# A change to a kernel

A Trainium2 kernel in raw Bass. Each change is traced through the code before it is run; then its result is given, and at the end why.

## The inputs

From the reference program:

~~~python
kernel_name = 'mk_decoder_preln_d1_seqx_r8_3be545'
~~~

The reference program's inputs, by name, type and shape:

~~~text
x: float32 [4, 256, 256]
itok_BxS_13_99985: int32 [4, 256]
ctx_2048: float32 [4, 256, 256]
L0_attn_W_attn: float32 [256, 768]
L0_attn_W_proj: float32 [256, 256]
L0_attn_lambda_q1: float32 [256]
L0_attn_lambda_k1: float32 [256]
L0_attn_lambda_q2: float32 [256]
L0_attn_lambda_k2: float32 [256]
L0_ffn_router_w: float32 [256, 8]
L0_ffn_w1: float32 [8, 256, 1024]
L0_ffn_w2: float32 [8, 512, 256]
L0_ffn_w_gate: float32 [256, 1024]
L0_ffn_w_up: float32 [256, 1024]
L0_ffn_w_down: float32 [1024, 256]
~~~

## The kernel

This version passes the check below. Parts that the changes do not touch are left out, as marked.

~~~python
from contextlib import ExitStack
import numpy as np
import concourse.bass as bass
from concourse import mybir
F32 = mybir.dt.float32
BF16 = mybir.dt.bfloat16
I32 = mybir.dt.int32
U32 = mybir.dt.uint32
ALU = mybir.AluOpType
ACT = mybir.ActivationFunctionType
AXX = mybir.AxisListType.X
P = 128
B, S, D = 4, 256, 256
T = B * S
TT = T // P
TB = S // P
HALF = T // 2
TH = HALF // P
KD = D // P
H = 16
HD = D // H
HP = 32
Q4 = 4
NQ = H // Q4
LAMBDA_INIT = 0.2
SCALE = float(HD // 2) ** -0.5
EPS = 1e-5
Q_PARTS = (0, 0, 1, 0, 2, 1)
K_PARTS = (0, 1, 0, 2, 0, 1)
NT = len(Q_PARTS)
KS_ROWS = NT * HD
KA_ROWS = KS_ROWS + 3
XE = 4
VOCAB = 12500
PER_X = VOCAB // XE
E = 8
INTER = 512
SHARED = 1024
NM = (T * 2 + E * (P - 1)) // P
MAGIC = float(0x5F3759DF)
HEADS_IN_SLOT = (2, 2, 1, 1, 2, 1, 1, 1)
HEADS_AT_END = (3, 2)
WARM_UP = 3
def decoder_layer(nc, x, ids, ctxT, w_qk, w_v, w_proj, lam_vecs, router_w, w1, w2, w_gate, w_up, w_down,
                  ident_c, coef_c, iota_c, before_c, tiles_c, out):
    with ExitStack() as ctx:
        def sb(name, shape, dt=F32):
            return ctx.enter_context(nc.sbuf_tensor(name, shape, dt))
        def sem(name):
            return ctx.enter_context(nc.semaphore(name))
# ... lines 51 to 70 left out
        big = sb("big", [P, 24576])
        qst = big[:, 0:8192].bitcast(BF16).rearrange("p (h t) -> p h t", h=H)
        kst = big[:, 8192:16384].bitcast(BF16).rearrange("p (h t) -> p h t", h=H)
        vall = big[:, 16384:18432].rearrange("p (t h d) -> p t h d", t=TT, h=H)
        vaug = big[:, 18432:19456].rearrange("p (t h d) -> p t h d", t=TB, h=H)
        pt = big[:, 19456:21504].rearrange("p (s n) -> p s n", s=2)
        osb = big[:, 21504:22528].rearrange("p (q t) -> p q t", q=NQ)
        onn = big[:, 22528:23040].rearrange("p (t h d) -> p t h d", t=TB, h=H)
        onT = big[:, 23040:23552].rearrange("p (t k n) -> p t k n", t=TB, k=KD)
        rcp = sb("rcp", [P, TB, Q4])
        mid = sb("mid", [P, 6144])
        parts = mid[:, :].bitcast(BF16).rearrange("p (w j b t) -> p w j b t", w=2, j=3, b=2)
        rmax = sb("rmax", [P, TB, H])
        nmf = sb("nmf", [2 * H, 2, P])
        nmp = sb("nmp", [2 * H, 3, P], BF16)
        ct = sb("ct", [P, XE, KD, D])
        moe = sb("moe", [P, 3584])
        xmask = moe[:, 0:2048].bitcast(BF16).rearrange("p (e t) -> p e t", e=XE)
# ... lines 89 to 93 left out
        idb = moe[:, 2048:3072].bitcast(I32)
        zrow = sb("zrow", [P, D])
        before = sb("before", [P, P])
        beforeb = sb("beforeb", [P, P], BF16)
        onesb = sb("onesb", [P, P], BF16)
        tiles = sb("tiles", [1, NM, E - 1])
        tge = sb("tge", [1, NM, E - 1])
        eidf = sb("eidf", [1, NM])
        eid = sb("eid", [1, NM], I32)
        chosen = sb("chosen", [P, TT, E], BF16)
        cnt = sb("cnt", [P, 6, E])
# ... lines 105 to 111 left out
        pm = mid[:, 5120:6144].rearrange("p (s t) -> p s t", s=2)
        msg = pm
        rw = sb("rw", [P, KD, E])
        iota = sb("iota", [P, E])
        lg = sb("lg", [P, TT, E])
        mx8 = sb("mx8", [P, TT, 8])
        ix8 = sb("ix8", [P, TT, 8], U32)
        ixf = sb("ixf", [P, TT, 2])
        oh = sb("oh", [P, 2, TT, E])
        gw = sb("gw", [P, 4, TT])
        W1S, W2S, W2O = KD * 2 * INTER, INTER // P * D, E * KD * 2 * INTER
        w1v = big[:, 0:W2O].rearrange("p (e k f) -> p e k f", e=E, k=KD)
        w2v = big[:, W2O:W2O + E * W2S].rearrange("p (e k n) -> p e k n", e=E, k=INTER // P)
        gat = big[:, 0:2 * TT * D].rearrange("p (r t d) -> p r t d", r=2, t=TT)
        ps_s = [ctx.enter_context(nc.psum_tensor(f"ps_s{i}", [P, 512], F32)) for i in range(2)]
        ps_t = [ctx.enter_context(nc.psum_tensor(f"ps_t{i}", [P, 1024], F32)) for i in range(2)]
        ps_o = ctx.enter_context(nc.psum_tensor("ps_o", [P, 512], F32))
        ps_m = ctx.enter_context(nc.psum_tensor("ps_m", [P, 512], F32))
        qk_dram = nc.dram_tensor("qk_parts", (2, 3, KD, P, T), BF16, kind="Internal").ap()
        xp_dram = nc.dram_tensor("routed_rows", (NM * P, D), F32, kind="Internal").ap()
        yp_dram = nc.dram_tensor("routed_out", (NM * P, D), F32, kind="Internal").ap()
        mx_dram = nc.dram_tensor("mx_parts", (3, TB, H, P), BF16, kind="Internal").ap()
        ld_x = [sem(f"ld_x{i}") for i in range(2)]
        ld_c = sem("ld_c")
        ld_ids = sem("ld_ids")
        ld_ident = sem("ld_ident")
        ld_wqk = sem("ld_wqk")
        ld_wv = sem("ld_wv")
        ld_wp = sem("ld_wp")
        ld_ct = sem("ld_ct")
        ld_rw = sem("ld_rw")
        s_const = sem("s_const")
        dve_step = sem("dve_step")
        act_step = sem("act_step")
        coef_ok = sem("coef_ok")
        lam_dot = sem("lam_dot")
        lam_exp = sem("lam_exp")
        h_ready = sem("h_ready")
        hT_ps = sem("hT_ps")
        hT_sb = sem("hT_sb")
        qk_ps = sem("qk_ps")
        qk_f = sem("qk_f")
        qk_h = sem("qk_h")
        qk_t = sem("qk_t")
        qk_l = sem("qk_l")
        qk_out = [sem(f"qk_out{i}") for i in range(2)]
        qk_in = [sem(f"qk_in{i}") for i in range(2)]
        v_ps = sem("v_ps")
        v_sb = sem("v_sb")
        s_ready = sem("s_ready")
        s_used = sem("s_used")
        rm_T = sem("rm_T")
        nm_ready = sem("nm_ready")
        aug_out = sem("aug_out")
        aug_in = sem("aug_in")
        t_ready = sem("t_ready")
        p_ready = sem("p_ready")
        pv_done = sem("pv_done")
        o_evac = sem("o_evac")
        ot_ready = sem("ot_ready")
        bt_ready = sem("bt_ready")
        onT_ok = sem("onT_ok")
        nm_read = sem("nm_read")
        on_ready = sem("on_ready")
        pr_ready = sem("pr_ready")
# ... lines 177 to 197 left out
        ld_we = sem("ld_we")
        zr_ok = sem("zr_ok")
        zr_out = sem("zr_out")
        scat = sem("scat")
        gu_ps = sem("gu_ps")
# ... lines 203 to 223 left out
        FS, FB = SHARED // P, INTER // P
        block = ctx.enter_context(nc.Block())
        class Steps:
            def __init__(self, eng, s):
                self.eng, self.s, self.n, self.off = eng, s, 0, None
            def done(self, ins):
                self.n += 1
                ins.then_inc(self.s, 1)
            def wait(self):
                self.eng.wait_ge(self.s, self.n if self.off is None else self.off + self.n)
        @block.sync
        def _(sp):
            for hf in range(2):
                sp.dma_start(xs[:, hf * TH:(hf + 1) * TH, :], x_rows[:, hf * TH:(hf + 1) * TH, :]).then_inc(ld_x[hf], 16)
            sp.dma_start(lamv[:], lam_vecs.partition_broadcast(P)).then_inc(ld_c, 16)
            sp.dma_start(coefc[:], coef_c).then_inc(ld_c, 16)
            sp.dma_start(iota[:], iota_c).then_inc(ld_c, 16)
            sp.dma_start(before[:], before_c).then_inc(ld_lt, 16)
            sp.dma_start(tiles[:], tiles_c).then_inc(ld_lt, 16)
            sp.dma_start(wp[:], w_proj).then_inc(ld_wp, 16)
            sp.dma_start(idb, ids.partition_broadcast(P)).then_inc(ld_ids, 16)
            sp.dma_start(rw[:], router_w.rearrange("(k p) e -> p k e", p=P)).then_inc(ld_rw, 16)
            for hf in range(2):
                tok = slice(hf * HALF, (hf + 1) * HALF)
                for w in range(2):
                    sp.wait_ge(qk_h, 4 * hf + 2 * w + 2)
                    sp.wait_ge(qk_l, 4 * hf + 2 * w + 2)
                    for j in range(3):
                        sp.dma_start(qk_dram[w, j, :, :, tok].rearrange("b p t -> p b t"),
                                     parts[:, w, j, :, tok]).then_inc(qk_out[hf], 16)
                sp.wait_ge(qk_out[hf], 96)
                for dst, w, of in ((qst, 0, Q_PARTS), (kst, 1, K_PARTS)):
                    for j, part in enumerate(of):
                        src = qk_dram[w, part, :, :, tok].rearrange("b (h d) t -> d (b h) t", d=HD)
                        sp.dma_start(dst[HD * j:HD * (j + 1), :, tok], src).then_inc(qk_in[hf], 16)
                if hf == 0:
                    sp.dma_start(ct[:], ctxT).then_inc(ld_ct, 16)
            sp.wait_ge(zr_ok, 1)
            sp.dma_start(xp_dram.rearrange("(n p) d -> p n d", p=P),
                         zrow[:].unsqueeze(1).broadcast_to([P, NM, D])).then_inc(zr_out, 16)
            def aug(b):
                sp.wait_ge(nm_ready, b + 1)
                sp.dma_start(mx_dram.rearrange("j t h n -> (t h) j n"), nmp[:, :, :]).then_inc(aug_out, 16)
                sp.wait_ge(aug_out, 16 * b + 16)
                for tt in range(TB):
                    sp.dma_start(qst[KS_ROWS:KA_ROWS, :, bass.ds(b * S + tt * P, P)],
                                 mx_dram[:, tt, :, :]).then_inc(aug_in, 16)
            for b in range(B):
                if b > 0:
                    sp.wait_ge(aug_in, 32 * b)
                aug(b)
            sp.wait_ge(x1_ok, B + 1)
            sp.wait_ge(mask_ok, 1)
            for o, w in enumerate((w_gate, w_up)):
                sp.dma_start(wsg[:, o, :, :], w.rearrange("(k p) f -> p k f", p=P)).then_inc(ld_ws, 16)
            sp.dma_start(wsd, w_down.rearrange("(k p) n -> p k n", p=P)).then_inc(ld_ws, 16)
            for e in range(E):
                sp.dma_start(w1v[:, e, :, :], w1[e].rearrange("(k p) f -> p k f", p=P)).then_inc(ld_we, 16)
                sp.dma_start(w2v[:, e, :, :], w2[e].rearrange("(k p) n -> p k n", p=P)).then_inc(ld_we, 16)
            def load_rows(i, par):
                sp.wait_ge(xT_ps, i + 1)
                sp.dma_start(xt[:, par, :], xp_dram[bass.ds(i * P, P), :]).then_inc(ld_xt[par], 16)
            sp.wait_ge(scat, 16 * 2 * TT)
            with sp.Fori(0, NM // 2) as j:
                for par in range(2):
                    load_rows(2 * j + par, par)
            load_rows(NM - 1, 0)
            for hf in range(2):
                sp.wait_ge(fin_ok, TH * (hf + 1))
                sp.dma_start(out_rows[:, hf * TH:(hf + 1) * TH, :], xs[:, hf * TH:(hf + 1) * TH, :]).then_inc(s_out, 16)
            sp.wait_ge(s_out, 32)
        @block.gpsimd
        def _(pool):
            pool.memset(vaug[:, :, :, :], 0.0).then_inc(pool_step, 1)
            pool.wait_ge(pool_step, 1)
            pool.memset(vaug[:, :, :, HD:HD + 1], 1.0).then_inc(s_const, 1)
            pool.wait_ge(s_const, 1)
            pool.memset(kst[KS_ROWS:KA_ROWS, :, :], 1.0).then_inc(s_const, 1)
            pool.wait_ge(s_const, 2)
            pool.memset(zrow[:], 0.0).then_inc(zr_ok, 1)
            pool.memset(onesb[:], 1.0).then_inc(lt_ok, 1)
            pool.wait_ge(ld_lt, 32)
# ... lines 306 to 311 left out
            for e in range(1, XE):
# ... lines 313 to 322 left out
                if e == XE - 1:
                    pool.tensor_copy(xmask[:, e, :], xge[:, c, :]).then_inc(mask_ok, 1)
            def vcopy(b, src):
                pool.wait_ge(pv_done, 8 * b + 2)
                pool.tensor_copy(vaug[:, :, :, 0:HD], src).then_inc(vaug_ok, 1)
            pool.wait_ge(v_sb, 4)
            pool.wait_ge(s_const, 2)
            with pool.Fori(0, B) as b:
                vcopy(b, vall[:, bass.ds(b * TB, TB), :, :])
            pool.wait_ge(mask_ok, 1)
            for n in range(2 * XE * KD):
                hf, e, fb = n // 8, (n % 8) // 2, n % 2
                pool.wait_ge(xp_pm, n + 1)
                if hf == 1:
                    pool.wait_ge(xy_ps, TH)
                pool.tensor_tensor(aT[:, n % 8, :], pm[:, n % 2, :], xmask[:, e, hf * HALF:(hf + 1) * HALF],
                                   ALU.mult).then_inc(xa_ok, 1)
            pool.wait_ge(pos_ok, 1)
            pool.wait_ge(zr_out, 16)
            for t in range(TT):
                for r in range(2):
                    pool.indirect_dma_start(out=xp_dram[:, :],
                                            out_offset=bass.IndirectOffsetOnAxis(ap=pos[:, r * TT + t:r * TT + t + 1], axis=0),
                                            in_=hn[:, t, :], in_offset=None).then_inc(scat, 16)
            def store_rows(i, par):
                pool.wait_ge(my_sb, i + 3)
                pool.dma_start(yp_dram[bass.ds(i * P, P), :], ysb[:, par, :]).then_inc(y_out[par], 16)
            with pool.Fori(0, NM // 2) as j:
                for par in range(2):
                    store_rows(2 * j + par, par)
            store_rows(NM - 1, 0)
            pool.wait_ge(y_out[0], 16 * (NM // 2 + 1))
            pool.wait_ge(y_out[1], 16 * (NM // 2))
            for t in range(TT):
                for r in range(2):
# ... lines 358 to 361 left out
        def _(act):
# ... lines 363 to 369 left out
            def evac_hT(stage, hf, banks):
                for k in range(KD):
                    n = 4 * stage + 2 * hf + k + 1
                    act.wait_ge(hT_ps, n)
                    act.activation(hT[:, k, hf * HALF:(hf + 1) * HALF], banks[k], ACT.Copy).then_inc(hT_sb, 1)
            for hf in range(2):
                evac_hT(0, hf, (ps_s[0][:], ps_s[1][:]))
                if hf == 0:
                    act.wait_ge(coef_ok, 1)
                for n in range(4 * hf, 4 * hf + 4):
# ... lines 380 to 384 left out
                    sc = coef[:, 0:1] if w == 0 else 1.0
                    act.activation(fq[:, n % 2, :], bank, ACT.Copy, scale=sc).then_inc(qk_f, 1)
                    act.activation(parts[:, w, 0, blk, hf * HALF:(hf + 1) * HALF], bank, ACT.Copy, scale=sc).then_inc(qk_h, 1)
                for i, bank in enumerate((ps_o, ps_m)):
                    t = hf * TH + 2 * i
                    act.wait_ge(v_ps, 2 * hf + i + 1)
                    act.activation(vall[:, t:t + 2, :, :], bank[:].rearrange("p (t h d) -> p t h d", t=2, h=H),
                                   ACT.Copy).then_inc(v_sb, 1)
            def weights(b, i):
                act.wait_ge(t_ready, 8 * b + i + 1)
                act.wait_ge(pv_done, 8 * b + i + 1)
                act.activation(pt[:, i % 2, :], ps_t[i % 2][:], ACT.Exp).then_inc(p_ready, 1)
            def batch(b, following):
                for i in range(2, 8):
                    weights(b, i)
                    if i % 2 == 0 or i == 7:
                        q = i // 2 - 1 if i < 7 else NQ - 1
                        act.wait_ge(pv_done, 8 * b + 2 * q + 4)
                        act.wait_ge(ot_ready, 4 * b + q + 1)
                        act.activation(osb[:, q, :], ps_o[:, 0:S], ACT.Copy).then_inc(o_evac, 1)
                if following:
                    for i in range(2):
                        weights(b + 1, i)
                act.wait_ge(bt_ready, b + 2)
                act.activation(onT.rearrange("p t k n -> p (t k n)"), ps_m[:], ACT.Copy).then_inc(onT_ok, 1)
# ... lines 410 to 415 left out
            LB = (ps_o[:], ps_m[:])
# ... lines 417 to 425 left out
            def shared_act(hf, fs):
                for f in fs:
                    m = FS * hf + f
                    act.wait_ge(gu_ps, m + 1)
                    if m >= 2:
                        act.wait_ge(ga_ok, m - 1)
                    act.activation(sg[:, m % 2, :], ps_t[m % 2][:, 0:512], ACT.Silu).then_inc(gu_sg, 1)
            def tile_in(i, par):
                act.wait_ge(xT_ps, i + 3)
                act.wait_ge(mu_ps, i + 1)
                act.activation(xtT[:, par, :], ps_o[:, 0:D], ACT.Copy).then_inc(xT_sb, 1)
            def tile_silu(i, par):
                act.wait_ge(mg_ps, i + 1)
                act.wait_ge(ma_ok, i + 1)
                act.activation(msg[:, par, :], ps_t[par][:, 0:INTER], ACT.Silu).then_inc(m_sg, 1)
            def tile_turn(i, par):
                act.wait_ge(at_ps, i + 3)
                act.wait_ge(my_ps, i + 1)
                act.activation(maT[:, par, :], ps_m[:], ACT.Copy).then_inc(at_sb, 1)
# ... lines 445 to 451 left out
            tile_silu(0, 0)
            with act.Fori(0, NM // 2) as j:
                for par in range(2):
                    i = 2 * j + par
                    tile_in(i + 1, 1 - par)
                    tile_turn(i, par)
                    tile_silu(i + 1, 1 - par)
            tile_turn(NM - 1, 0)
            shared_act(1, range(FS))
        @block.vector
        def _(dve):
            mine = Steps(dve, dve_step)
            dve.sem_inc(s_used, 2)
            def layernorm(stage, hf, arrived):
                t0 = hf * TH
                for t in range(t0, t0 + TH):
                    arrived(t)
                    mine.done(dve.bn_stats(st6[:, t, :], xs[:, t, :]))
                mine.wait()
                for t in range(t0, t0 + TH):
                    mine.done(dve.bn_aggr(mv[:, t, :], st6[:, t, :]))
                mine.wait()
                ts = slice(t0, t0 + TH)
                var, half, y, a, c = (nw[:, i, ts] for i in range(5))
                mine.done(dve.tensor_scalar(var, mv[:, ts, 1], EPS, None, ALU.add))
# ... lines 477 to 481 left out
                for _ in range(3):
# ... lines 483 to 487 left out
                    mine.wait()
                for t in range(t0, t0 + TH):
                    dve.tensor_scalar(hn[:, t, :], xs[:, t, :], mv[:, t, 0:1], nw[:, 2, t:t + 1],
                                      ALU.subtract, ALU.mult).then_inc(h_ready, 1)
            layernorm(0, 0, lambda t: dve.wait_ge(ld_x[0], 16))
            dve.wait_ge(ld_c, 48)
            for i in range(2):
                dve.tensor_tensor_reduce(lamv[:, 2 * i, :], lamv[:, 2 * i, :], lamv[:, 2 * i + 1, :], 1.0, 0.0,
                                         ALU.mult, ALU.add, lam[:, i:i + 1]).then_inc(lam_dot, 1)
            dve.wait_ge(lam_exp, 1)
            mine.done(dve.tensor_tensor(lam[:, 4:5], lam[:, 2:3], lam[:, 3:4], ALU.subtract))
            mine.wait()
            mine.done(dve.tensor_scalar(lam[:, 5:6], lam[:, 4:5], LAMBDA_INIT, None, ALU.add))
            mine.wait()
            dve.tensor_scalar(coef[:], coefc[:, 1:2], lam[:, 5:6], coefc[:, 0:1], ALU.mult, ALU.add).then_inc(coef_ok, 1)
            layernorm(0, 1, lambda t: dve.wait_ge(ld_x[1], 16))
            for hf in range(2):
                for n in range(4 * hf, 4 * hf + 4):
                    w, blk = (n % 4) // 2, n % 2
                    high, middle, low = (parts[:, w, j, blk, hf * HALF:(hf + 1) * HALF] for j in range(3))
                    dve.wait_ge(qk_f, n + 1)
                    dve.wait_ge(qk_h, n + 1)
                    dve.tensor_tensor(tq[:, n % 2, :], fq[:, n % 2, :], high, ALU.subtract).then_inc(qk_t, 1)
                    dve.wait_ge(qk_t, n + 1)
                    mine.done(dve.tensor_copy(middle, tq[:, n % 2, :]))
                    mine.wait()
                    dve.tensor_tensor(low, tq[:, n % 2, :], middle, ALU.subtract).then_inc(qk_l, 1)
            def score_max(n, h):
                dve.wait_ge(s_ready, n + 1)
                dve.tensor_reduce(rmax[:, :, h:h + 1], ps_s[h % 2][:].rearrange("p (t s) -> p t s", t=TB),
                                  AXX, ALU.max).then_inc(s_used, 1)
            def minus_max(b):
                dve.wait_ge(rm_T, b + 1)
                if not (isinstance(b, int) and b == 0):
                    dve.wait_ge(aug_out, 16 * b)
                dve.tensor_scalar(nmf[:, 0, :], ps_m[0:2 * H, 0:P], -1.0, None, ALU.mult).then_inc(nm_read, 1)
                dve.wait_ge(nm_read, b + 1)
                mine.done(dve.tensor_copy(nmp[:, 0, :], nmf[:, 0, :]))
                mine.wait()
                mine.done(dve.tensor_tensor(nmf[:, 1, :], nmf[:, 0, :], nmp[:, 0, :], ALU.subtract))
                mine.wait()
                mine.done(dve.tensor_copy(nmp[:, 1, :], nmf[:, 1, :]))
                mine.wait()
                dve.tensor_tensor(nmp[:, 2, :], nmf[:, 1, :], nmp[:, 1, :], ALU.subtract).then_inc(nm_ready, 1)
            def normalise(b, q):
                dve.wait_ge(ot_ready, 4 * b + q + 5)
                quad = ps_m[:, 0:TB * P].rearrange("p (t j c) -> p t j c", t=TB, j=Q4)
                mine.done(dve.reciprocal(rcp[:], quad[:, :, :, HD]))
                mine.wait()
                if q == 0:
                    dve.wait_ge(bt_ready, b + 1)
                dve.tensor_tensor(onn[:, :, Q4 * q:Q4 * (q + 1), :], quad[:, :, :, 0:HD],
                                  rcp[:].unsqueeze(3).broadcast_to([P, TB, Q4, HD]), ALU.mult).then_inc(on_ready, 1)
            dve.sem_inc(x1_ok, 1)
            for b in range(2):
                for h in range(H):
                    score_max(H * b + h, h)
                minus_max(b)
            def batch(b, more, tok):
                heads = iter(range(H))
                def maxima(n):
                    if more:
                        for _ in range(n):
                            h = next(heads)
                            score_max(H * b + 2 * H + h, h)
                for i in range(8):
                    maxima(HEADS_IN_SLOT[i])
                    if i in (3, 5, 7):
                        normalise(b, (i - 3) // 2)
                normalise(b, NQ - 1)
                for n in HEADS_AT_END:
                    maxima(n)
                dve.wait_ge(pr_ready, b + 1)
                dve.scalar_tensor_tensor(out=tok, in0=ps_m[:], scalar=1.0 - LAMBDA_INIT, in1=tok,
                                         op0=ALU.mult, op1=ALU.add).then_inc(x1_ok, 1)
                if more:
                    minus_max(b + 2)
            xflat = xs[:, :, :].rearrange("p t d -> p (t d)")
            def rows_of(b):
                return xflat[:, bass.ds(b * (TB * D), TB * D)]
            per = NQ + 3
            n0 = mine.n
            with dve.Fori(0, 2) as b:
                mine.off = b * per
                batch(b, True, rows_of(b))
            assert mine.n == n0 + per
            mine.off, mine.n = None, n0 + 2 * per
            layernorm(1, 0, lambda t: dve.wait_ge(x1_ok, 3))
            for b in (2, 3):
                batch(b, False, rows_of(b))
            layernorm(1, 1, lambda t: dve.wait_ge(x1_ok, B + 1))
            def add_experts(t):
                dve.wait_ge(xy_ps, t + 1)
                dve.tensor_tensor(xs[:, t, :], ps_s[t % 2][:, 0:D], xs[:, t, :], ALU.add).then_inc(x2_ok, 1)
                dve.wait_ge(x2_ok, t + 1)
            for hf in range(2):
# ... lines 584 to 590 left out
            def shared_mult(hf, fs):
                for f in fs:
                    m = FS * hf + f
                    dve.wait_ge(gu_sg, m + 1)
                    if hf == 1:
                        dve.wait_ge(gy_ps, TH)
                    dve.tensor_tensor(aT[:, f, :], ps_t[m % 2][:, 512:1024], sg[:, m % 2, :], ALU.mult).then_inc(ga_ok, 1)
            shared_mult(0, range(0, 2))
            dve.wait_ge(lg_ps, 1)
            mine.done(dve.tensor_copy(lg[:], ps_o[:, 0:TT * E].rearrange("p (t e) -> p t e", t=TT)))
            mine.wait()
            for t in range(TT):
# ... lines 603 to 610 left out
            for r in range(2):
                mine.done(dve.tensor_tensor(oh[:, r, :, :], iota[:].unsqueeze(1).broadcast_to([P, TT, E]),
                                            ixf[:, :, r:r + 1].broadcast_to([P, TT, E]), ALU.is_equal))
            mine.wait()
            dve.tensor_tensor(chosen[:], oh[:, 0, :, :], oh[:, 1, :, :], ALU.add).then_inc(ch_ok, 1)
            def shared_add(hf):
                for t in range(hf * TH, hf * TH + TH):
                    dve.wait_ge(gy_ps, t + 1)
                    dve.tensor_tensor(xs[:, t, :], ps_s[t % 2][:, 0:D], xs[:, t, :], ALU.add).then_inc(gy_ok, 1)
            shared_mult(0, range(2, 4))
            dve.wait_ge(rk_ps, 1)
# ... lines 622 to 632 left out
            mine.done(dve.tensor_tensor(starts, ends, n_f, ALU.subtract))
            mine.done(dve.tensor_tensor(tge[:], tiles[:], ends[0:1, 0:E - 1].unsqueeze(1).broadcast_to([1, NM, E - 1]), ALU.is_ge))
            mine.wait()
            mine.done(dve.scalar_tensor_tensor(out=posf[:], in0=starts.unsqueeze(1).broadcast_to([P, TT, E]),
# ... lines 637 to 657 left out
            def tile_mult(i, par):
                dve.wait_ge(m_sg, i + 1)
                dve.wait_ge(mu_ps, i + 3)
                dve.wait_ge(at_ps, i + 1)
                dve.tensor_tensor(ma[:, par, :], ps_t[par][:, 512:1024], msg[:, par, :], ALU.mult).then_inc(ma_ok, 1)
            def tile_out(i, par, stored):
                dve.wait_ge(my_ps, i + 3)
                if stored is not None:
                    dve.wait_ge(y_out[par], stored)
                dve.tensor_copy(ysb[:, par, :], ps_s[par][:, 0:D]).then_inc(my_sb, 1)
            tile_mult(0, 0)
            tile_mult(1, 1)
            tile_out(0, 0, None)
            tile_mult(2, 0)
            tile_out(1, 1, None)
            with dve.Fori(1, NM // 2) as j:
                for par in range(2):
                    i = 2 * j + par
                    tile_mult(i + 1, 1 - par)
                    tile_out(i, par, 16 * j)
            tile_out(NM - 1, 0, 16 * (NM // 2))
            shared_mult(1, range(FS))
            for hf in range(2):
                dve.wait_ge(gath[hf], 32 * TH)
                for t in range(hf * TH, hf * TH + TH):
# ... lines 683 to 689 left out
                    if hf == 0:
                        ins.then_inc(fin_ok, 1)
                    else:
                        mine.done(ins)
                        mine.wait()
            for t in range(TH, TT):
                dve.wait_ge(gy_ps, t + 1)
                dve.tensor_tensor(xs[:, t, :], ps_s[t % 2][:, 0:D], xs[:, t, :], ALU.add).then_inc(fin_ok, 1)
        @block.tensor
        def _(pe):
            def transposes(stage, hf, banks):
                for k in range(KD):
                    pe.wait_ge(h_ready, 8 * stage + TH * (hf + 1))
                    n = 4 * stage + 2 * hf + k
                    if n >= 2:
                        pe.wait_ge(hT_sb, n - 1)
                    for t in range(TH):
                        last = pe.transpose(banks[k][:, t * P:(t + 1) * P], hn[:, hf * TH + t, k * P:(k + 1) * P], ident[:])
                    last.then_inc(hT_ps, 1)
# ... lines 709 to 714 left out
            for _ in range(WARM_UP):
                pe.matmul(ps_t[0][:, 0:512], ident[:], ident[:].unsqueeze(1).broadcast_to([P, 4, P]), start=True, stop=True)
            pe.wait_ge(ld_wqk, 16)
            for hf in range(2):
                tok = slice(hf * HALF, (hf + 1) * HALF)
                transposes(0, hf, ps_s)
                pe.wait_ge(hT_sb, 2 * hf + 2)
                for n in range(4 * hf, 4 * hf + 4):
                    if hf == 1:
                        pe.wait_ge(qk_h, n - 3)
                    bank = ps_t[(n % 4) // 2][:, (n % 2) * 512:(n % 2 + 1) * 512]
                    for k in range(KD):
                        last = pe.matmul(bank, wqk[:, k, (n % 4) * P:(n % 4 + 1) * P], hT[:, k, tok],
                                         start=(k == 0), stop=(k == KD - 1))
                    last.then_inc(qk_ps, 1)
                if hf == 0:
                    pe.wait_ge(ld_wv, 16)
                for i, bank in enumerate((ps_o, ps_m)):
                    if hf == 1:
                        pe.wait_ge(v_sb, i + 1)
                    for t in range(2):
                        tt = hf * TH + 2 * i + t
                        for k in range(KD):
                            last = pe.matmul(bank[:, t * D:(t + 1) * D], hT[:, k, tt * P:(tt + 1) * P], wv[:, k, :],
                                             start=(k == 0), stop=(k == KD - 1))
                    last.then_inc(v_ps, 1)
            def scores(n, h, rows, keys):
                pe.wait_ge(s_used, n + 1)
                for tt in range(TB):
                    last = pe.matmul(ps_s[h % 2][:, tt * S:(tt + 1) * S], rows(h, tt), keys(h), start=True, stop=True)
                last.then_inc(s_ready, 1)
            def rows_of(b):
                return (lambda h, tt: qst[0:KS_ROWS, h, bass.ds(b * S + tt * P, P)],
                        lambda h: kst[0:KS_ROWS, h, bass.ds(b * S, S)])
            def max_rows(b):
                pe.wait_ge(s_used, H * b + H + 2)
                pe.transpose(ps_m[0:2 * H, 0:P], rmax[:, :, :].rearrange("p t h -> p (t h)"), ident[:]).then_inc(rm_T, 1)
            def exps_in(b, i):
                q, st = i // 2, i % 2
                if i == 0:
                    pe.wait_ge(aug_in, 32 * b + 32)
                pe.wait_ge(p_ready, 8 * b + i + 1)
                for j in range(Q4):
                    h = Q4 * q + j
                    last = pe.matmul(ps_t[i % 2][:, j * S:(j + 1) * S], kst[0:KA_ROWS, h, bass.ds(b * S + st * P, P)],
                                     qst[0:KA_ROWS, h, bass.ds(b * S, S)], start=True, stop=True)
                last.then_inc(t_ready, 1)
            def batch(b, more, following):
                heads = iter(range(H))
                if more:
                    rows, keys = rows_of(b + 2)
                def maxima(n):
                    if more:
                        for _ in range(n):
                            h = next(heads)
                            scores(H * b + 2 * H + h, h, rows, keys)
                def values(i):
                    q, st = i // 2, i % 2
                    pe.wait_ge(p_ready, 8 * b + i + 3)
                    if st == 0:
                        pe.wait_ge(o_evac, 4 * b + q + 1)
                    for j in range(Q4):
                        h = Q4 * q + j
                        last = pe.matmul(ps_o[HP * j:HP * (j + 1), 0:S], vaug[:, st, h, :], pt[:, i % 2, j * S:(j + 1) * S],
                                         start=(st == 0), stop=(st == TB - 1))
                    last.then_inc(pv_done, 1)
                def turn_quad(q):
                    pe.wait_ge(o_evac, 4 * b + q + 2)
                    if q == 0:
                        pe.wait_ge(x1_ok, b + 1)
                        pe.wait_ge(nm_read, b + 2 if more else B)
                    else:
                        pe.wait_ge(on_ready, 4 * b + q)
                    for tt in range(TB):
                        last = pe.transpose(ps_m[:, tt * P:(tt + 1) * P], osb[:, q, tt * P:(tt + 1) * P], ident[:])
                    last.then_inc(ot_ready, 1)
                pe.wait_ge(vaug_ok, b + 1)
                for i in range(8):
                    if 0 < i < 7:
                        exps_in(b, i + 1)
                    elif i == 7 and following:
                        exps_in(b + 1, 0)
                    maxima(HEADS_IN_SLOT[i])
                    values(i)
                    if i in (3, 5, 7):
                        turn_quad((i - 3) // 2)
                turn_quad(NQ - 1)
                if following:
                    exps_in(b + 1, 1)
                maxima(HEADS_AT_END[0])
                pe.wait_ge(on_ready, 4 * b + 4)
                for tt in range(TB):
                    rows_n = onn[:, tt, :, :].rearrange("p h d -> p (h d)")
                    for k in range(KD):
                        last = pe.transpose(ps_m[:, (KD * tt + k) * P:(KD * tt + k + 1) * P], rows_n[:, k * P:(k + 1) * P],
                                            ident[:])
                last.then_inc(bt_ready, 1)
                maxima(HEADS_AT_END[1])
                pe.wait_ge(onT_ok, b + 1)
                for tt in range(TB):
                    for k in range(KD):
                        last = pe.matmul(ps_m[:, tt * D:(tt + 1) * D], onT[:, tt, k, :], wp[:, k, :],
                                         start=(k == 0), stop=(k == KD - 1))
                last.then_inc(pr_ready, 1)
                if more:
                    pe.wait_ge(x1_ok, b + 2)
                    max_rows(b + 2)
            pe.sem_inc(ot_ready, NQ)
            pe.sem_inc(bt_ready, 1)
            pe.wait_ge(qk_in[0], 192)
            for b in range(2):
                for h in range(H):
                    scores(H * b + h, h, lambda h, tt: qst[0:KS_ROWS, h, b * S + tt * P:b * S + (tt + 1) * P],
                           lambda h: kst[0:KS_ROWS, h, b * S:(b + 1) * S])
                if b == 0:
                    pe.wait_ge(v_sb, 4)
                else:
                    pe.wait_ge(nm_read, 1)
                max_rows(b)
            pe.wait_ge(qk_in[1], 192)
            pe.wait_ge(qk_h, 8)
            pe.wait_ge(s_const, 2)
            pe.wait_ge(ld_wp, 16)
            for i in range(2):
                exps_in(0, i)
            with pe.Fori(0, 2) as b:
                batch(b, True, True)
            batch(2, False, True)
            pe.wait_ge(s_used, H * B + 2)
            transposes(1, 0, ps_s)
            batch(3, False, False)
            def experts_up(n):
                hf, e, fb = n // 8, (n % 8) // 2, n % 2
                if n >= 4:
                    pe.wait_ge(xp_pm, n - 3)
                bank = ps_t[(n % 4) // 2][:, (n % 2) * 512:(n % 2 + 1) * 512]
                for k in range(KD):
                    last = pe.matmul(bank, ct[:, e, k, fb * P:(fb + 1) * P], hT[:, k, hf * HALF:(hf + 1) * HALF],
                                     start=(k == 0), stop=(k == KD - 1))
                last.then_inc(xp_ps, 1)
            pe.wait_ge(ld_ct, 16)
            pe.wait_ge(p_ready, 8 * B + 2)
            pe.wait_ge(hT_sb, 6)
            for hf in range(2):
                for n in range(8 * hf, 8 * hf + 8):
                    if n == 4:
                        transposes(1, 1, (ps_o, ps_m))
                    if n == 8:
                        pe.wait_ge(hT_sb, 8)
                    experts_up(n)
                if hf == 1:
                    transposes(2, 0, (ps_o, ps_m))
                for t in range(TH):
                    tt = hf * TH + t
                    pe.wait_ge(xa_ok, 8 * hf + 8)
                    if tt >= 2:
                        pe.wait_ge(x2_ok, tt - 1)
                    for i in range(8):
                        last = pe.matmul(ps_s[tt % 2][:, 0:D], aT[:, i, t * P:(t + 1) * P], ct[:, i // 2, i % 2, :],
                                         start=(i == 0), stop=(i == 7))
                    last.then_inc(xy_ps, 1)
            def shared_up(hf, fs):
                tok = slice(hf * HALF, (hf + 1) * HALF)
                for f in fs:
                    m = FS * hf + f
                    if m >= 2:
                        pe.wait_ge(ga_ok, m - 1)
                    for o in range(2):
                        for k in range(KD):
                            last = pe.matmul(ps_t[m % 2][:, o * 512:(o + 1) * 512], wsg[:, o, k, f * P:(f + 1) * P],
                                             hT[:, k, tok], start=(k == 0), stop=(k == KD - 1))
                    last.then_inc(gu_ps, 1)
            def shared_down(hf):
                pe.wait_ge(ga_ok, FS * (hf + 1))
                for t in range(TH):
                    tt = hf * TH + t
                    if t >= 2:
                        pe.wait_ge((gy_ok, fin_ok)[hf], tt - 1)
                    for f in range(FS):
                        last = pe.matmul(ps_s[tt % 2][:, 0:D], aT[:, f, t * P:(t + 1) * P], wsd[:, f, :],
                                         start=(f == 0), stop=(f == FS - 1))
                    last.then_inc(gy_ps, 1)
# ... lines 897 to 899 left out
            shared_up(0, range(0, 2))
            transposes(2, 1, (ps_o, ps_m))
            pe.wait_ge(ld_rw, 16)
            pe.wait_ge(hT_sb, 12)
            for tt in range(TT):
                for k in range(KD):
                    last = pe.matmul(ps_o[:, tt * E:(tt + 1) * E], hT[:, k, tt * P:(tt + 1) * P], rw[:, k, :],
                                     start=(k == 0), stop=(k == KD - 1))
            last.then_inc(lg_ps, 1)
            shared_up(0, range(2, 4))
            pe.wait_ge(ch_ok, 1)
            pe.wait_ge(lt_ok, 2)
            pe.matmul(ps_m[:, 0:TT * E], beforeb[:], chosen[:].rearrange("p t e -> p (t e)"), start=True, stop=False,
                      skip_group_check=True)
            for t in range(TT - 1):
                later = TT - 1 - t
# ... lines 916 to 923 left out
            def expert_of(i):
                return pe.value_load(eid[0:1, bass.ds(i, 1)], min_val=0, max_val=E - 1)
            def turn_rows(i, par, loads):
                pe.wait_ge(ld_xt[par], loads)
                pe.wait_ge(xT_sb, i) if not isinstance(i, int) or i > 0 else None
                for k in range(KD):
                    last = pe.transpose(ps_o[:, k * P:(k + 1) * P], xt[:, par, k * P:(k + 1) * P], ident[:])
                last.then_inc(xT_ps, 1)
            def up(i, par):
                e = expert_of(i)
                pe.wait_ge(xT_sb, i + 1)
                pe.wait_ge(ma_ok, i + 1)
                for o, done in ((0, mg_ps), (1, mu_ps)):
                    for k in range(KD):
                        last = pe.matmul(ps_t[par][:, o * 512:(o + 1) * 512], xtT[:, par, k * P:(k + 1) * P],
                                         big[:, bass.ds(e * W1S + (2 * k + o) * INTER, INTER)],
                                         start=(k == 0), stop=(k == KD - 1))
                    last.then_inc(done, 1)
            def turn_hidden(i, par):
                pe.wait_ge(ma_ok, i + 3)
                pe.wait_ge(at_sb, i) if not isinstance(i, int) or i > 0 else None
                for f in range(FB):
                    last = pe.transpose(ps_m[:, f * P:(f + 1) * P], ma[:, par, f * P:(f + 1) * P], ident[:])
                last.then_inc(at_ps, 1)
            def down(i, par):
                e = expert_of(i)
                pe.wait_ge(at_sb, i + 1)
                pe.wait_ge(my_sb, i + 1)
                for f in range(FB):
                    last = pe.matmul(ps_s[par][:, 0:D], maT[:, par, f * P:(f + 1) * P],
                                     big[:, bass.ds(e * W2S + W2O + f * D, D)], start=(f == 0), stop=(f == FB - 1))
                last.then_inc(my_ps, 1)
# ... lines 956 to 968 left out
            down(NM - 1, 0)
            pe.wait_ge(ma_ok, NM + 2)
            pe.wait_ge(my_sb, NM + 2)
            shared_up(1, range(FS))
            shared_down(1)
def _consts():
    p = np.arange(P)
    ident = np.eye(P, dtype=np.float32)
    first = (p % HD) < HD // 2
    coef = np.stack([np.where(first, SCALE, 0.0), np.where(first, 0.0, -SCALE)], axis=1).astype(np.float32)
    iota = np.tile(np.arange(E, dtype=np.float32), (P, 1))
    before = (p[:, None] < p[None, :]).astype(np.float32)
    tiles = np.repeat(np.arange(NM, dtype=np.float32)[:, None], E - 1, axis=1)[None]
    return {"ident": ident, "coef": coef, "iota": iota, "before": before, "tiles": tiles}
def kernel(x, itok_BxS_13_99985, ctx_2048, L0_attn_W_attn, L0_attn_W_proj, L0_attn_lambda_q1, L0_attn_lambda_k1,
# ... lines 984 to 987 left out
    C = D // 2
# ... lines 989 to 995 left out
    ctxT = np.asarray(ctx_2048).transpose(2, 0, 1).reshape(KD, P, XE, D).transpose(1, 2, 0, 3)
# ... lines 997 to 1008 left out
    for name, a in arrays.items():
        a = np.ascontiguousarray(a)
        feeds[f"in_{name}"] = a
        args.append(nc.dram_tensor(f"in_{name}", a.shape, mybir.dt.from_np(a.dtype), kind="ExternalInput").ap())
    args.append(nc.dram_tensor("out_0", (B, S, D), F32, kind="ExternalOutput").ap())
# ... lines 1014 to 1017 left out
~~~

## The check

Each version is built for the chip and then run in the instruction-level simulator with its race detector on. The run must end, and the outputs must be finite and agree with the reference within bounds. A version can fail by a data race, a semaphore race, a deadlock, NaN or inf, wrong values, a read of memory that it has not written, or a refusal by the build. The simulator fills memory that was never written with NaN and refuses most reads of bytes that still belong to an earlier tile.

## Change 1, to the kernel above

~~~diff
--- before.py
+++ after.py
@@ -28,6 +28,7 @@
 Q_PARTS = (0, 0, 1, 0, 2, 1)
 K_PARTS = (0, 1, 0, 2, 0, 1)
 NT = len(Q_PARTS)
+PIECES = (((0, S), (S, HALF)), ((HALF, T),))
 KS_ROWS = NT * HD
 KA_ROWS = KS_ROWS + 3
 XE = 4
@@ -127,6 +128,7 @@
         ps_t = [ctx.enter_context(nc.psum_tensor(f"ps_t{i}", [P, 1024], F32)) for i in range(2)]
         ps_o = ctx.enter_context(nc.psum_tensor("ps_o", [P, 512], F32))
         ps_m = ctx.enter_context(nc.psum_tensor("ps_m", [P, 512], F32))
+        FIRST_S = (ps_s[0], ps_s[1], ps_o)
         qk_dram = nc.dram_tensor("qk_parts", (2, 3, KD, P, T), BF16, kind="Internal").ap()
         xp_dram = nc.dram_tensor("routed_rows", (NM * P, D), F32, kind="Internal").ap()
         yp_dram = nc.dram_tensor("routed_out", (NM * P, D), F32, kind="Internal").ap()
@@ -155,7 +157,7 @@
         qk_t = sem("qk_t")
         qk_l = sem("qk_l")
         qk_out = [sem(f"qk_out{i}") for i in range(2)]
-        qk_in = [sem(f"qk_in{i}") for i in range(2)]
+        qk_in = [sem(f"qk_in{i}") for i in range(3)]
         v_ps = sem("v_ps")
         v_sb = sem("v_sb")
         s_ready = sem("s_ready")
@@ -250,17 +252,14 @@
                     sp.wait_ge(qk_l, 4 * hf + 2 * w + 2)
                     for j in range(3):
                         sp.dma_start(qk_dram[w, j, :, :, tok].rearrange("b p t -> p b t"),
-                                     parts[:, w, j, :, tok]).then_inc(qk_out[hf], 16)
-                sp.wait_ge(qk_out[hf], 96)
-                for dst, w, of in ((qst, 0, Q_PARTS), (kst, 1, K_PARTS)):
-                    for j, part in enumerate(of):
-                        src = qk_dram[w, part, :, :, tok].rearrange("b (h d) t -> d (b h) t", d=HD)
-                        sp.dma_start(dst[HD * j:HD * (j + 1), :, tok], src).then_inc(qk_in[hf], 16)
-                if hf == 0:
-                    sp.dma_start(ct[:], ctxT).then_inc(ld_ct, 16)
-            sp.wait_ge(zr_ok, 1)
-            sp.dma_start(xp_dram.rearrange("(n p) d -> p n d", p=P),
-                         zrow[:].unsqueeze(1).broadcast_to([P, NM, D])).then_inc(zr_out, 16)
+                                     parts[:, w, j, :, tok]).then_inc(qk_out[w], 16)
+                for piece, (t0, t1) in enumerate(PIECES[hf]):
+                    for dst, w, of in ((qst, 0, Q_PARTS), (kst, 1, K_PARTS)):
+                        if piece == 0:
+                            sp.wait_ge(qk_out[w], 48 * (hf + 1))
+                        for j, part in enumerate(of):
+                            src = qk_dram[w, part, :, :, t0:t1].rearrange("b (h d) t -> d (b h) t", d=HD)
+                            sp.dma_start(dst[HD * j:HD * (j + 1), :, t0:t1], src).then_inc(qk_in[hf + piece], 16)
             def aug(b):
                 sp.wait_ge(nm_ready, b + 1)
                 sp.dma_start(mx_dram.rearrange("j t h n -> (t h) j n"), nmp[:, :, :]).then_inc(aug_out, 16)
@@ -272,6 +271,11 @@
                 if b > 0:
                     sp.wait_ge(aug_in, 32 * b)
                 aug(b)
+                if b == 1:
+                    sp.dma_start(ct[:], ctxT).then_inc(ld_ct, 16)
+                    sp.wait_ge(zr_ok, 1)
+                    sp.dma_start(xp_dram.rearrange("(n p) d -> p n d", p=P),
+                                 zrow[:].unsqueeze(1).broadcast_to([P, NM, D])).then_inc(zr_out, 16)
             sp.wait_ge(x1_ok, B + 1)
             sp.wait_ge(mask_ok, 1)
             for o, w in enumerate((w_gate, w_up)):
@@ -512,9 +516,9 @@
                     mine.done(dve.tensor_copy(middle, tq[:, n % 2, :]))
                     mine.wait()
                     dve.tensor_tensor(low, tq[:, n % 2, :], middle, ALU.subtract).then_inc(qk_l, 1)
-            def score_max(n, h):
+            def score_max(n, h, bank):
                 dve.wait_ge(s_ready, n + 1)
-                dve.tensor_reduce(rmax[:, :, h:h + 1], ps_s[h % 2][:].rearrange("p (t s) -> p t s", t=TB),
+                dve.tensor_reduce(rmax[:, :, h:h + 1], bank[:].rearrange("p (t s) -> p t s", t=TB),
                                   AXX, ALU.max).then_inc(s_used, 1)
             def minus_max(b):
                 dve.wait_ge(rm_T, b + 1)
@@ -541,7 +545,8 @@
             dve.sem_inc(x1_ok, 1)
             for b in range(2):
                 for h in range(H):
-                    score_max(H * b + h, h)
+                    n = H * b + h
+                    score_max(n, h, FIRST_S[n % len(FIRST_S)])
                 minus_max(b)
             def batch(b, more, tok):
                 heads = iter(range(H))
@@ -549,7 +554,7 @@
                     if more:
                         for _ in range(n):
                             h = next(heads)
-                            score_max(H * b + 2 * H + h, h)
+                            score_max(H * b + 2 * H + h, h, ps_s[h % 2])
                 for i in range(8):
                     maxima(HEADS_IN_SLOT[i])
                     if i in (3, 5, 7):
@@ -738,10 +743,9 @@
                             last = pe.matmul(bank[:, t * D:(t + 1) * D], hT[:, k, tt * P:(tt + 1) * P], wv[:, k, :],
                                              start=(k == 0), stop=(k == KD - 1))
                     last.then_inc(v_ps, 1)
-            def scores(n, h, rows, keys):
-                pe.wait_ge(s_used, n + 1)
+            def scores(bank, h, rows, keys):
                 for tt in range(TB):
-                    last = pe.matmul(ps_s[h % 2][:, tt * S:(tt + 1) * S], rows(h, tt), keys(h), start=True, stop=True)
+                    last = pe.matmul(bank[:, tt * S:(tt + 1) * S], rows(h, tt), keys(h), start=True, stop=True)
                 last.then_inc(s_ready, 1)
             def rows_of(b):
                 return (lambda h, tt: qst[0:KS_ROWS, h, bass.ds(b * S + tt * P, P)],
@@ -767,7 +771,8 @@
                     if more:
                         for _ in range(n):
                             h = next(heads)
-                            scores(H * b + 2 * H + h, h, rows, keys)
+                            pe.wait_ge(s_used, H * b + 2 * H + h + 1)
+                            scores(ps_s[h % 2], h, rows, keys)
                 def values(i):
                     q, st = i // 2, i % 2
                     pe.wait_ge(p_ready, 8 * b + i + 3)
@@ -821,17 +826,19 @@
                     max_rows(b + 2)
             pe.sem_inc(ot_ready, NQ)
             pe.sem_inc(bt_ready, 1)
-            pe.wait_ge(qk_in[0], 192)
+            pe.wait_ge(v_sb, 4)
             for b in range(2):
+                pe.wait_ge(qk_in[b], 192)
+                rows, keys = rows_of(b)
                 for h in range(H):
-                    scores(H * b + h, h, lambda h, tt: qst[0:KS_ROWS, h, b * S + tt * P:b * S + (tt + 1) * P],
-                           lambda h: kst[0:KS_ROWS, h, b * S:(b + 1) * S])
-                if b == 0:
-                    pe.wait_ge(v_sb, 4)
-                else:
+                    n = H * b + h
+                    if n >= len(FIRST_S):
+                        pe.wait_ge(s_used, n + 3 - len(FIRST_S))
+                    scores(FIRST_S[n % len(FIRST_S)], h, rows, keys)
+                if b == 1:
                     pe.wait_ge(nm_read, 1)
                 max_rows(b)
-            pe.wait_ge(qk_in[1], 192)
+            pe.wait_ge(qk_in[2], 192)
             pe.wait_ge(qk_h, 8)
             pe.wait_ge(s_const, 2)
             pe.wait_ge(ld_wp, 16)
~~~

### Trace

1. Hunks, in order.
- `PIECES` added: token ranges 0-256 and 256-512 for half 0, 512-1024 for half 1.
- `FIRST_S = (ps_s[0], ps_s[1], ps_o)` names three existing PSUM banks.
- `qk_in` grows from two semaphores to three.
- SP: stores of `parts` now count on `qk_out[w]`; loads of `qst`/`kst` are cut by piece and count on `qk_in[hf + piece]`; the `ct` load and the zeroing of `xp_dram` leave this place.
- SP: both reappear after `aug(1)`.
- DVE: `score_max` takes a bank; the first 32 heads rotate over three banks, later ones use `ps_s[h % 2]`.
- PE: `scores` loses its `s_used` wait; the wait goes to the callers. The first phase waits for `v_sb` 4 up front, for `qk_in[b]` per batch, then for `qk_in[2]`.

2. Can `qk_out[w]` be met by the wrong increments? Half 0 issues three stores for w=0 (48) and three for w=1 (48). Piece 0 waits `qk_out[0] >= 48`, then `qk_out[1] >= 48`. Half 1's stores are issued only after both waits, as they follow in SP's program. So when 48 is awaited at most 48 can arrive, and when 96 is awaited at most 96. The full count means that all the data landed, which is what the Trainium skill requires of a DMA semaphore. Piece 1 of half 0 has no wait of its own, but follows the piece 0 waits on the same issuing queue.

3. Does the `qst` load read bytes still being stored? After `qk_out[0] >= 48`, the w=1 stores may be in flight. They write `qk_dram[1, ...]`; the `qst` load reads `qk_dram[0, part, :, :, t0:t1]`. Those are disjoint, and the `kst` load waits on `qk_out[1]`. Half 1 stores write tokens 512-1024 while half 0 loads read 0-512, so the ranges do not meet.

4. Counts on `qk_in`. Half 0 piece 0 gives 6 + 6 = 12 DMAs, 192 on `qk_in[0]`; piece 1 gives 192 on `qk_in[1]`; half 1 gives 192 on `qk_in[2]`. PE waits for 192 on each. `qk_in[b]` for b=0 covers tokens 0-256 and for b=1 tokens 256-512, exactly S=256 per batch. Batch 0's matmuls read `qst[0:96, h, 0:256]` while piece 1 may write 256-512, disjoint bytes in each partition. Batches 2 and 3 read 512 onward inside the Fori, after `pe.wait_ge(qk_in[2], 192)`. A load has 16 partitions with 16 head rows of 512 bytes each; descriptor counts are tiny.

5. Is `ps_o` free when head n=2 first writes it? Its former use is the V product, read by ACT with `.then_inc(v_sb, 1)`. The increments run ps_o, ps_m for half 0 (1, 2), then ps_o, ps_m for half 1 (3, 4). `pe.wait_ge(v_sb, 4)` now stands before every score, so ps_o and ps_m have both been read. ps_s[0] and ps_s[1] held the hT transposes; PE waited for `hT_sb` 4 before half 1's projections. So n=0, 1, 2 without an `s_used` wait are covered.

6. Rotation by hand, with `s_used` = 2 + maxima done. n=3 goes to ps_s[0] and waits for 3 + 3 - 3 = 3: one maximum, head 0, the reader of ps_s[0]. n=4 waits for 4: head 1 has read ps_s[1]. n=5 waits for 5: head 2 has read ps_o. n=16 (b=1, h=0) uses 16 % 3 = 1 and waits for 16: maxima 0-13 done, and n=13 was the last user of bank 1. n=31 uses bank 1 and waits for 31: maxima 0-28 done, n=28 was its last user. DVE picks `FIRST_S[n % len(FIRST_S)]` with the same n and waits for `s_ready` n+1, so reader and writer agree.

7. The seam to two banks. n=32 writes ps_s[0]; its last occupant is n=30 (30 % 3 = 0). The caller's wait is `H*b + 2*H + h + 1` = 33, so maxima 0-30 are done. n=33 writes ps_s[1], last used by n=31, and waits for 34: maxima 0-31. From then on the distance is two, as each bank alternates. All callers printed carry either form of the wait, so none was lost with the line removed from `scores`.

8. Does ps_o pass cleanly to `values`? n=29 (29 % 3 = 2) is the last score there. `max_rows(1)` waits for `s_used` 16 + 16 + 2 = 34, all 32 maxima, before PE can reach `values`. ACT's copy from ps_o waits for `pv_done` and stands after the P·V matmuls. No reader and writer overlap.

9. `rmax` and ps_m. `max_rows(0)` waits for 18: maxima 0-15. It needs ps_m free, and `v_sb` 4 came earlier. DVE starts head 16 only after `minus_max(0)` has waited for `rm_T` 1, so `rmax` is not overwritten under the transpose. `max_rows(1)` still waits for `nm_read` 1. PE may meanwhile write scores 16-18, in other banks than ps_m.

10. Can the earlier `v_sb` wait deadlock? It needs ACT to finish half 1, which needs PE's V matmuls, already issued, and DVE's split of both halves, which stands before `score_max` on DVE. No score is needed for any of it. The ACT lines between are left out, but nothing in the changed code feeds them.

11. `ct` and the zeroing. `aug(1)` waits for `nm_ready` 2, made by DVE before its Fori with `aug_out` 16 from `aug(0)`. PE reads `ct` only after `ld_ct` 16, and needs no `ct` before that. `zr_ok` comes from an early pool memset with no dependence on SP's later work. Pool's scatter waits for `zr_out` 16, so zeros land first. `aug(2)` follows without depending on either. `ct` is a tensor of its own.

12. Later use of `mid` as `pm`. Half 1's stores read `parts`; the loads behind `qk_in[2]` are issued after `qk_out[0]` and `qk_out[1]` reach 96, and PE waits for `qk_in[2]` before the expert work that feeds `pm`. The chain survives the new counting.

13. Build side. `rows_of(b)` with a Python integer uses `bass.ds(int, P)`, the form `exps_in(0, i)` already builds. `ps_o` is [P, 512] F32, the same shape as ps_s, so the two matmul halves of 256 and the DVE view both fit one bank. The DVE may read PSUM with this one tensor input. No SBUF or PSUM is added, only one semaphore; the full number in use cannot be formed with lines left out.

14. Weighing. The riskiest new access is the score write into ps_o, at n=2 against ACT's V copy and at n=5, 8, ... against DVE's maxima; `pe.wait_ge(v_sb, 4)` closes the first and `pe.wait_ge(s_used, n + 3 - len(FIRST_S))` the second. Left-out lines might hold another user of `qk_in` or `qk_out`, a small remainder. The forecast is that the version should pass.

Verdict before the run: it passes the check (chance of passing: 90 in 100).

### Result

The version deadlocked.

~~~text
DeadlockException: Deadlock detected!
simulate(): machine quiescent with 6 timeline(s) still parked — deadlock:
  The program has branches, so an instruction said to be still to come may never run.
  Core 0: PE is stuck at I-1801 (EventSemaphore, just before kernel.py:763): qk_in2 (Sem128) is 0 and must be >= 192. Nothing found on this core adds to it.
  Core 0: DVE is stuck at I-1013 (TensorReduce, kernel.py:521): s_ready (Sem131) is 32 and must be >= 33. PE I-1847 (Matmult, kernel.py:748) would add 1, but comes 19 instructions after I-1801, where PE is stuck; 15 more instructions would add to it.
  Core 0: SP is stuck at I-138 (DMACopy, kernel.py:265): nm_ready (Sem134) is 2 and must be >= 3. DVE I-1143 (TensorTensor, kernel.py:535) would add 1, but comes 59 instructions after I-1013, where DVE is stuck.
  Core 0: ACT is stuck at I-491 (EventSemaphore, just before kernel.py:400): t_ready (Sem137) is 0 and must be >= 1. PE I-1807 (Matmult, kernel.py:763) would add 1, but comes 6 instructions after I-1801, where PE is stuck; 23 more instructions would add to it.
  Core 0: PL is stuck at I-3550 (FusedRegOps, just before kernel.py:331): pv_done (Sem139) is 2 and must be >= 10. PE I-1884 (Matmult, kernel.py:783) would add 1, but comes 30 instructions after I-1801, where PE is stuck; 23 more instructions would add to it.
~~~

## Trying a fix

PE is parked at `pe.wait_ge(qk_in[2], 192)`: `qk_in2` is 0 and nothing adds to it. The change's load line counts on `qk_in[hf + piece]`. `PIECES` gives half 0 two pieces, indices 0 and 1, but half 1 has only piece 0, so its index is 1 + 0 = 1. Its 12 loads therefore add 192 to `qk_in[1]`, which ends at 384, and step 4 of the trace counted them on the wrong semaphore. DVE, SP, ACT and PL wait, directly or through one another, for PE work behind that wait. A repair can number the three pieces 0, 1 and 2. The change gives `qk_in` three semaphores for three pieces, so the index is the place to mend.

~~~diff
--- before.py
+++ after.py
@@ -260,5 +260,5 @@
                         for j, part in enumerate(of):
                             src = qk_dram[w, part, :, :, t0:t1].rearrange("b (h d) t -> d (b h) t", d=HD)
-                            sp.dma_start(dst[HD * j:HD * (j + 1), :, t0:t1], src).then_inc(qk_in[hf + piece], 16)
+                            sp.dma_start(dst[HD * j:HD * (j + 1), :, t0:t1], src).then_inc(qk_in[2 * hf + piece], 16)
             def aug(b):
                 sp.wait_ge(nm_ready, b + 1)
~~~

With `2 * hf + piece` the indices are 0, 1 and 2, each with 12 loads, so every wait for 192 asks for the full count of one piece. PE then reaches `exps_in(0, 0)`. No memory or semaphore is added. The run stopped before the two-bank seam, the return of `ps_o` to the value product and the use of `ct`, so a hidden fault there is possible; the counts in the printed lines hold, and left-out lines remain a small risk. Chance of passing: 90 in 100.

The patched version passed the check.

The run confirms the new index: PE gets past its wait on `qk_in[2]`, and the later phases that the deadlock hid pass too, on the simulator only, as the patched version was not run on a chip. The patch cures the fault by giving each piece its own semaphore. It adds no wait and gives up no part of the change. Spelling out the index per piece in `PIECES` would do as well.

## Why change 1 failed

A wait is met only by increments on its own semaphore, so each index that a waiter names has to be produced by some expression on the incrementing side. The rule follows from the code. Before the change, `qk_in[hf]` ran over the same two indices that PE awaited. A chip would hang too (not run), since PE's wait is never met.

The trace in hindsight. Step 4 went wrong: "half 1 gives 192 on `qk_in[2]`". Step 1 had copied the expression `qk_in[hf + piece]`, but step 4 took the index from the purpose of the three semaphores and never put hf=1, piece=0 into it. `PIECES[1]` is `((HALF, T),)`, so `enumerate` gives only piece 0. That one substitution would have shown the fault.

Step 4's claim that `qk_in[b]` covers "for b=1 tokens 256-512" is incomplete for the failing version, since `qk_in[1]` also counted half 1's loads. Its row size of 512 bytes holds for half 0 only: half 1's rows are 1024 bytes, which changes nothing in the outcome. Step 12 rests on the same error when it speaks of "the loads behind `qk_in[2]`". Step 14 put the remaining risk in unseen users of `qk_in` or `qk_out`, though the printed increment settled the case. The bank rotation in steps 6 and 7 recounts correctly, and the patched version passed with it unchanged.

To carry over. When a change splits loop pieces over an enlarged list of semaphores, evaluate the index expression for every (outer, inner) pair and total the increments per semaphore against each wait. An index that no pair produces leaves its waiter stuck, unless another instruction adds to it. One that several pairs produce mixes increments of different transfers, which is safe for a wait for all of them; a wait for only some of them also needs the other increments ordered after it, or after the ones that it counts.
